# A change to a kernel

A Trainium2 kernel in raw Bass. Each change is traced through the code before it is run; then its result is given, and at the end why.

## The inputs

From the reference program:

~~~python
kernel_name = 'mk_gnn_ffn_d1_gnn_r8_44c1ef'
~~~

The reference program's inputs, by name, type and shape:

~~~text
x: float32 [6250, 256]
src: int32 [100000]
dst: int32 [100000]
edge_attr_64: float32 [100000, 64]
L0_gnn_W: float32 [256, 256]
L0_gnn_A: float32 [1, 576]
L0_ffn_Wr: float32 [256, 8]
L0_ffn_br: float32 [8]
L0_ffn_W1: float32 [8, 256, 256]
L0_ffn_b1: float32 [8, 256]
L0_ffn_g1: float32 [8, 256]
L0_ffn_be1: float32 [8, 256]
L0_ffn_m1: float32 [8, 256]
L0_ffn_v1: float32 [8, 256]
L0_ffn_W2: float32 [8, 256, 256]
L0_ffn_b2: float32 [8, 256]
L0_ffn_g2: float32 [8, 256]
L0_ffn_be2: float32 [8, 256]
L0_ffn_m2: float32 [8, 256]
L0_ffn_v2: float32 [8, 256]
L0_ffn_Wo: float32 [8, 256, 256]
L0_ffn_bo: float32 [8, 256]
~~~

## The kernel

This version passes the check below. Parts that the changes do not touch are left out, as marked.

~~~python
from contextlib import ExitStack
# ... lines 2 to 7 stand in the diff
ALU = mybir.AluOpType
ACT = mybir.ActivationFunctionType
# ... lines 10 to 15 stand in the diff
CAP = TILES * 128
ROW = F + 2
KC = F // 128
SPAN = 32
ROWS_D = EDGES // SPAN
PS = 125
CB = 5
# ... lines 23 to 28 stand in the diff
    1: [("nt0", 0)],
    2: [("scores", 0), ("nt1", 0)],
    3: [("nt2", 0), ("colmax", 0)],
# ... lines 32 to 35 left out
    8: [("aggregate", 0), ("nt2", 1), ("colmax", 1)],
# ... lines 37 to 39 left out
    13: [("aggregate", 1)],
# ... lines 41 to 44 left out
    19: [("turn_x", None)],
# ... lines 46 to 48 left out
    23: [("base", None)],
}
SLOTS = 24
def layer_order():
    out = []
    for n in range(EXPERTS + 2):
        for layer, e in ((1, n), (2, n - 1), (3, n - 2)):
            if 0 <= e < EXPERTS:
                out.append((layer, e))
    return out
LAYERS = layer_order()
def gnn_ffn_program(nc, x, src, dst, edge_attr, gnn_W, gnn_A, Wr, br, W1, b1, g1, be1, m1, v1,
                    W2, b2, g2, be2, m2, v2, Wo, bo, out):
    table = nc.dram_tensor("table", (NODES, ROW), F32, kind="Internal").ap()
    dst_rows = dst.rearrange("(r s) -> r s", s=SPAN)
    x_blocks = x.rearrange("(b p) f -> p b f", p=NB)
    table_blocks = table.rearrange("(b p) f -> p b f", p=NB)
    with ExitStack() as ctx:
        def sb(name, shape, dt=F32):
            return ctx.enter_context(nc.sbuf_tensor(name, shape, dt))
        def sem(name):
            return ctx.enter_context(nc.semaphore(name))
        def pair(name):
# ... lines 72 to 139 stand in the diff
        node6 = sb("node6", [NB, 6], BF16)
        spread = sb("spread", [128, TILES, 2])
        logit = sb("logit", [128, TILES])
        score = sb("score", [128, TILES])
# ... lines 144 to 150 stand in the diff
        lnmv = sb("lnmv", [NB, 2, 2])
# ... lines 152 to 169 stand in the diff
        p_mix = bank("p_mix")
        p_l1 = bank("p_l1")
        p_l2 = bank("p_l2")
        p_l3 = bank("p_l3")
        l_gnn = sem("l_gnn")
        l_dst = sem("l_dst")
# ... lines 176 to 181 stand in the diff
        awide_ready = sem("awide_ready")
        u_done = sem("u_done")
        gw_copied = sem("gw_copied")
        counts_ready = sem("counts_ready")
        counts_summed = sem("counts_summed")
        row_ready = sem("row_ready")
        window_loaded = sem("window_loaded")
# ... lines 189 to 194 left out
        bn_cols_ready = sem("bn_cols_ready")
        stats_ready = sem("stats_ready")
        std_ready = sem("std_ready")
        rstd_ready = sem("rstd_ready")
        table_rows = sem("table_rows")
        table_dots = sem("table_dots")
# ... lines 201 to 207 stand in the diff
        mine_ready = sem("mine_ready")
        colmax_ready = sem("colmax_ready")
        colmax_turned = sem("colmax_turned")
        node_ready = sem("node_ready")
        spread_done = sem("spread_done")
        score_ready = sem("score_ready")
# ... lines 214 to 219 stand in the diff
        projected = sem("projected")
        x1_ready = sem("x1_ready")
        moments_ready = sem("moments_ready")
# ... lines 223 to 228 stand in the diff
        r_exp_ready = sem("r_exp_ready")
        r_w_ready = sem("r_w_ready")
        w_turned = sem("w_turned")
        wT_ready = sem("wT_ready")
# ... lines 233 to 240 stand in the diff
        out_stored = sem("out_stored")
# ... lines 242 to 248 stand in the diff
                        experts(i - 1, *LAYERS[s])
# ... lines 250 to 255 stand in the diff
            group(GROUPS, False, True)
# ... lines 257 to 267 stand in the diff
            sp.dma_start(wr[:], Wr.rearrange("(c p) e -> p c e", p=128)).then_inc(l_small, 16)
            sp.dma_start(br_row[:], br.rearrange("(o e) -> o e", o=1)).then_inc(l_small, 16)
            sp.dma_start(bo_sb[:], bo).then_inc(l_small, 16)
            def store_rows(c, q, last=False):
                sp.wait_ge(table_dots, c + 1)
# ... lines 273 to 279 stand in the diff
                store_rows(CHUNKS - 2 + q, q, last=True)
            sp.wait_ge(starts_ready, 1)
            def load_edges(i, q):
                first = sp.value_load(starts[0:1, bass.ds(i * 2 + q, 1)], min_val=0, max_val=EDGES - CAP)
                for t, of in ((src_t, src), (dst_t, dst)):
# ... lines 285 to 291 stand in the diff
            def next_loads(i):
                for q in range(2):
                    sp.wait_ge(gathered[q], i * (16 * TILES))
# ... lines 295 to 307 stand in the diff
                store_out(i - 2)
            store_out(GROUPS - 2)
            store_out(GROUPS - 1)
            sp.wait_ge(out_stored, 16 * (GROUPS + 1))
        @block.gpsimd
        def _(pool):
            nc.gpsimd.memset(ones[:], 1.0)
            nc.gpsimd.memset(ident[:], 0.0)
# ... lines 316 to 341 stand in the diff
                        bass.IndirectOffsetOnAxis(ap=src_t[:, q, j:j + 1].bitcast(U32), axis=0)).then_inc(gathered[q], 16)
            for q in range(2):
                gather(0, q)
            with pool.Fori(1, GROUPS) as i:
# ... lines 346 to 348 left out
        def _(act):
            act.nop().then_inc(h1_ready, 1)
            act.nop().then_inc(h2_ready, 1)
            act.nop().then_inc(out_stored, 16)
            act.wait_ge(consts_ready, 1)
            act.wait_ge(l_bn, 160)
            for l in range(2):
                last = nc.scalar.activation(bn_tmp[:, l, :], bn_in[:, 5 * l + 4, :], ACT.Sqrt, bias=eps_bn[0:EXPERTS * KC, :])
            last.then_inc(bn_var_ready, 1)
            def table_chunk(c, q):
# ... lines 359 to 361 left out
                wait(act, table_stored[q], (c - q) * 8)
                for b in range(CB):
                    last = nc.scalar.activation(tr[:, q, b, 0:F], xc[:, q, b, :], ACT.Identity,
                                                bias=nmr[:, q, b:b + 1], scale=rstd[:, q, b:b + 1])
# ... lines 366 to 368 left out
            with act.Fori(1, CHUNKS // 2) as i:
                for q in range(2):
                    table_chunk(i * 2 + q, q)
            def attention(i, what, q):
                b = i * 2 + (q or 0)
                if what in ("nt0", "nt1", "nt2"):
                    r = int(what[2])
                    lo, hi = NT_ROUNDS[r]
                    act.wait_ge(nt_done, b * 3 + r + 1)
                    if r == 0:
                        wait(act, spread_done, b)
                    nc.scalar.activation(mine_T[:, lo:hi, :].rearrange("p j e -> p (j e)"),
                                         p_nt[(r) % 2][0:NB, 0:(hi - lo) * 128], ACT.Copy, bias=1.0, scale=-1.0).then_inc(mine_ready, 1)
                elif what == "weights":
# ... lines 383 to 388 stand in the diff
                elif what == "moments":
                    act.wait_ge(moments_ready, i + 1)
# ... lines 391 to 397 stand in the diff
                        last = nc.scalar.activation(r_exp[:, z, :], p_mix[0:NB, z * EXPERTS:(z + 1) * EXPERTS], ACT.Exp,
                                                    bias=r_negmax[:, z:z + 1], accum_out=r_sum[:, z:z + 1])
# ... lines 400 to 419 stand in the diff
        def _(v):
            V = nc.vector
# ... lines 422 to 428 stand in the diff
                    V.bn_stats(st6[:, q, b, :], xc[:, q, b, :])
                v.drain()
                for b in range(CB):
                    last = V.bn_aggr(mv[:, q, b, :], st6[:, q, b, :])
                last.then_inc(stats_ready, 1)
            def scale(c, q):
                v.wait_ge(std_ready, c + 1)
                V.reciprocal(rstd[:, q, :], std[:, q, :])
                v.drain()
                V.scalar_tensor_tensor(out=nmr[:, q, :], in0=mv[:, q, :, 0], scalar=-1.0, in1=rstd[:, q, :],
                                       op0=ALU.mult, op1=ALU.mult).then_inc(rstd_ready, 1)
# ... lines 440 to 448 stand in the diff
                V.tensor_copy(sdst[:, bass.ds(c * CB, CB)], dots[:, q, 1, :])
# ... lines 450 to 464 stand in the diff
            V.tensor_copy(row_i[:], row_f[:]).then_inc(row_ready, 1)
# ... lines 466 to 480 stand in the diff
                V.tensor_tensor(bn_rows[:, 2 * l + 1, :], bn_in[:, 5 * l, :], bn_in[:, 5 * l + 3, :], ALU.subtract)
                v.drain()
                V.tensor_tensor(bn_rows[:, 2 * l + 1, :], bn_rows[:, 2 * l + 1, :], bn_rows[:, 2 * l, :], ALU.mult)
                v.drain()
                last = V.tensor_tensor(bn_rows[:, 2 * l + 1, :], bn_rows[:, 2 * l + 1, :], bn_in[:, 5 * l + 2, :], ALU.add)
            last.then_inc(bn_rows_ready, 1)
            v.wait_ge(start_turned, 1)
            V.tensor_copy(starts[:], p_att[0:1, 64:64 + BLOCKS]).then_inc(starts_ready, 1)
            v.wait_ge(bn_turned, 1)
            V.tensor_copy(bn_cols.rearrange("p n k -> p (n k)"), p_l3[:, 0:4 * EXPERTS * KC]).then_inc(bn_cols_ready, 1)
            dot_rows(0, 0)
            with v.Fori(0, CHUNKS // 2 - 1) as i:
                for q in (1, 0):
                    c = i * 2 + (1 if q else 2)
                    scale(c, q)
                    stats(c + 1, 1 - q)
                    dot_rows(c, q)
            scale(CHUNKS - 1, 1)
# ... lines 499 to 502 left out
            V.tensor_tensor(sdst_r[:], sdst[:], sdst3[:, :, 0], ALU.subtract)
# ... lines 504 to 506 left out
            V.tensor_tensor(sdst_r[:], sdst_r[:], sdst3[:, :, 1], ALU.subtract)
            v.drain()
            V.tensor_copy(sdst3[:, :, 2], sdst_r[:])
# ... lines 510 to 533 stand in the diff
                    V.tensor_copy(node6[:, 0:3], sdst3[:, bass.ds(b, 1), :].rearrange("p o k -> p (o k)"))
                    v.drain()
                    V.tensor_tensor(node_t[:, 1:2], node_t[:, 0:1], sdst[:, bass.ds(b, 1)], ALU.add)
                    v.drain()
                    V.scalar_tensor_tensor(out=node_t[:, 2:3], in0=node_t[:, 1:2], scalar=ALPHA, in1=node_t[:, 1:2],
                                           op0=ALU.mult, op1=ALU.max)
# ... lines 540 to 542 left out
                    V.tensor_tensor(node_t[:, 3:4], node_t[:, 2:3], node6[:, 3:4], ALU.subtract)
# ... lines 544 to 546 left out
                    V.tensor_tensor(node6[:, 5:6], node_t[:, 3:4], node6[:, 4:5], ALU.subtract).then_inc(node_ready, 1)
                elif what == "spread":
                    v.wait_ge(spread_done, b + 1)
                    V.tensor_reduce(spread[:], p_att[:, 128:128 + 6 * TILES].rearrange("p (j v k) -> p j v k", v=2, k=3),
                                    AX.X, ALU.add)
                    v.drain()
                    V.tensor_tensor(logit[:], t_edge[:, q, :], spread[:, :, 0], ALU.add)
                    v.drain()
                    V.scalar_tensor_tensor(out=score[:], in0=logit[:], scalar=ALPHA, in1=logit[:], op0=ALU.mult, op1=ALU.max)
                    v.drain()
                    V.tensor_tensor(logit[:], score[:], spread[:, :, 1], ALU.subtract)
                    v.drain()
                    V.tensor_scalar(score[:], logit[:], 0.0, None, ALU.min).then_inc(score_ready, 1)
# ... lines 560 to 580 stand in the diff
                        V.bn_stats(ln6[:, z, :], x1[:, z, :])
                    v.drain()
                    for z in range(2):
                        last = V.bn_aggr(lnmv[:, z, :], ln6[:, z, :])
                    last.then_inc(moments_ready, 1)
                elif what == "normalise":
                    v.wait_ge(lnstd_ready, i + 1)
                    wait(v, x_turned, i)
                    V.reciprocal(lnr[:], lnstd[:])
                    v.drain()
# ... lines 591 to 596 stand in the diff
                                    negate=True).then_inc(negmax_ready, 1)
                elif what == "gates":
                    v.wait_ge(r_exp_ready, i + 1)
                    V.reciprocal(r_inv[:], r_sum[:])
                    v.drain()
                    for z in range(2):
                        last = V.tensor_scalar(r_w[:, z, :], r_exp[:, z, :], r_inv[:, z:z + 1], None, ALU.mult)
                    last.then_inc(r_w_ready, 1)
# ... lines 605 to 626 stand in the diff
            pe.wait_ge(consts_ready, 1)
            pe.wait_ge(l_gnn, 48)
            for k in range(KC):
                for c in range(KC):
                    o = (k * KC + c) * 128
                    last = T.transpose(p_l1[:, o:o + 128], gw[:, c, k * 128:(k + 1) * 128], ident[:])
            last.then_inc(gwT_done, 1)
            pe.wait_ge(awide_ready, 1)
            for s in range(2):
                for c in range(KC):
                    last = T.matmul(p_l2[:, s * F:(s + 1) * F], a_wide[:, s * KC + c, :], gw[:, c, :],
                                    start=(c == 0), stop=(c == KC - 1))
            last.then_inc(u_done, 1)
            pe.wait_ge(counts_ready, 1)
            T.matmul(p_att[0:BLOCKS, 0:1], below_n[:], ones[0:PS, 0:1], start=True, stop=True).then_inc(counts_summed, 1)
# ... lines 642 to 648 stand in the diff
            pe.wait_ge(gw_copied, 1)
# ... lines 650 to 656 stand in the diff
                    r = int(what[2])
                    lo, hi = NT_ROUNDS[r]
                    if r == 0:
                        pe.wait_ge(other_ready[q], i + 1)
                        wait(pe, mine_ready, b * 3)
# ... lines 662 to 668 stand in the diff
                    wait(pe, score_ready, b)
                    T.transpose(p_att[0:NB, 0:128], colmax[:], ident[:]).then_inc(colmax_turned, 1)
                elif what == "spread":
                    pe.wait_ge(mine_ready, b * 3 + 3)
                    pe.wait_ge(node_ready, b + 1)
                    for j in range(TILES):
                        last = T.matmul(p_att[:, 128 + 6 * j:134 + 6 * j], mine_T[:, j, :], node6[:], start=True, stop=True)
                    last.then_inc(spread_done, 1)
                elif what == "aggregate":
                    pe.wait_ge(wgt_ready, b + 1)
                    wait(pe, agg_ready, b)
                    for j in range(TILES):
                        last = T.matmul(p_agg[0:NB, 0:F + 1], wgt[:, j, :], rows[:, q, j, 0:F + 1], start=(j == 0), stop=(j == TILES - 1))
                    last.then_inc(agg_done, 1)
                elif what == "turn":
                    pe.wait_ge(agg_ready, b + 1)
                    if q == 0:
                        wait(pe, base_ready, i)
# ... lines 687 to 693 stand in the diff
                    for c in range(KC):
                        last = T.matmul(p_mix[0:NB, F:2 * F], aggT[:, c, :], gwT[:, c, :], start=(c == 0), stop=(c == KC - 1))
                    last.then_inc(projected, 1)
                elif what == "turn_x":
                    pe.wait_ge(xn_ready, i + 1)
                    pe.wait_ge(x1_ready, i * 2 + 2)
                    for c in range(KC):
                        for z in range(2):
                            o = (c * 2 + z) * NB
                            last = T.transpose(p_mix[:, o:o + NB], xn[:, z, c * 128:(c + 1) * 128], ident[0:NB, 0:NB])
                    last.then_inc(x_turned, 1)
                elif what == "route":
                    pe.wait_ge(xT_ready, i + 1)
# ... lines 707 to 713 stand in the diff
                    pe.wait_ge(r_w_ready, i + 1)
                    for z in range(2):
                        last = T.transpose(p_mix[0:EXPERTS, z * NB:(z + 1) * NB], r_w[:, z, :], ident[0:NB, 0:NB])
                    last.then_inc(w_turned, 1)
                elif what == "base":
                    pe.wait_ge(wT_ready, i + 1)
                    for z in range(2):
                        last = T.matmul(p_mix[0:NB, z * F:(z + 1) * F], r_wT[:, z * NB:(z + 1) * NB], bo_sb[:], start=True, stop=True)
                    last.then_inc(bias_done, 1)
            def experts(g, layer, e):
                n = g * EXPERTS + e
# ... lines 725 to 751 stand in the diff
        'L0_ffn_g1', 'L0_ffn_be1', 'L0_ffn_m1', 'L0_ffn_v1', 'L0_ffn_W2', 'L0_ffn_b2', 'L0_ffn_g2', 'L0_ffn_be2',
        'L0_ffn_m2', 'L0_ffn_v2', 'L0_ffn_Wo', 'L0_ffn_bo']
def kernel(**inputs):
# ... lines 755 to 763 left out
    out = nc.dram_tensor("out_dram", (NODES, F), F32, kind="ExternalOutput").ap()
# ... lines 765 to 767 left out
~~~

## The check

Each version is built for the chip and then run in the instruction-level simulator with its race detector on. The run must end, and the outputs must be finite and agree with the reference within bounds. A version can fail by a data race, a semaphore race, a deadlock, NaN or inf, wrong values, a read of memory that it has not written, or a refusal by the build. The simulator fills memory that was never written with NaN and refuses most reads of bytes that still belong to an earlier tile.

## Change 1, to the kernel above

~~~diff
--- before.py
+++ after.py
@@ -2,6 +2,7 @@
 import concourse.bass as bass
 from concourse import mybir
 F32 = mybir.dt.float32
+F32R = mybir.dt.float32r
 BF16 = mybir.dt.bfloat16
 I32 = mybir.dt.int32
 U32 = mybir.dt.uint32
@@ -10,6 +11,7 @@
 AX = mybir.AxisListType
 NODES, EDGES, F, EDIM, EXPERTS = 6250, 100000, 256, 64, 8
 NB = 125
+NB_HALF = (NB + 1) // 2
 BLOCKS = NODES // NB
 GROUPS = BLOCKS // 2
 TILES = 17
@@ -23,6 +25,9 @@
 CHUNKS = BLOCKS // CB
 ALPHA, LN_EPS, BN_EPS = 0.2, 1e-5, 1e-3
 FAR = 1e30
+HI, LO = 0, 1
+STAGED = 6
+PRODUCTS = ((HI, HI), (HI, LO), (LO, HI))
 NT_ROUNDS = [(0, 6), (6, 12), (12, 17)]
 STEPS = {
     0: [("edges", 0)],
@@ -72,68 +77,55 @@
             return [sem(f"{name}{q}") for q in range(2)]
         def bank(name, dt=F32):
             return ctx.enter_context(nc.psum_tensor(name, [128, 2048 // (2 if dt == BF16 else 4)], dt))
-        w1 = sb("w1", [128, EXPERTS * KC, F])
-        w2 = sb("w2", [128, EXPERTS * KC, F])
-        wo = sb("wo", [128, EXPERTS * KC, F])
-        gw = sb("gw", [128, KC, F])
+        w1 = sb("w1", [128, 2, EXPERTS * KC, F], F32R)
+        w2 = sb("w2", [128, 2, EXPERTS * KC, F], F32R)
+        wo = sb("wo", [128, 2, EXPERTS * KC, F], F32R)
         gwT = sb("gwT", [128, KC, F])
         a_cols = sb("a_cols", [128, 2 * KC])
-        a_wide = sb("a_wide", [128, 2 * KC, 128])
         a_e = sb("a_e", [128, EDIM])
-        u_rows = sb("u_rows", [128, 2, F])
         wr = sb("wr", [128, KC, EXPERTS])
         br_row = sb("br_row", [1, EXPERTS])
         bo_sb = sb("bo_sb", [EXPERTS, F])
-        bn_in = sb("bn_in", [EXPERTS * KC, 10, 128])
-        bn_tmp = sb("bn_tmp", [EXPERTS * KC, 2, 128])
-        bn_rows = sb("bn_rows", [EXPERTS * KC, 4, 128])
         bn_cols = sb("bn_cols", [128, 4, EXPERTS * KC])
         ident = sb("ident", [128, 128])
         ident_b = sb("ident_b", [128, 128], BF16)
         ones = sb("ones", [128, 128])
         eps_ln = sb("eps_ln", [128, 1])
         eps_bn = sb("eps_bn", [128, 1])
-        dst_all = sb("dst_all", [PS, EDGES // PS], I32)
         bound_row_i = sb("bound_row_i", [128, BLOCKS], I32)
         bound_row = sb("bound_row", [128, BLOCKS])
         bound_col_i = sb("bound_col_i", [BLOCKS, 1], I32)
         bound_col = sb("bound_col", [BLOCKS, 1])
-        below = sb("below", [PS, BLOCKS, EDGES // PS // SPAN])
         below_n = sb("below_n", [PS, BLOCKS])
         row_f = sb("row_f", [BLOCKS, 1])
         row_i = sb("row_i", [BLOCKS, 1], I32)
-        window = sb("window", [BLOCKS, SPAN], I32)
-        in_row = sb("in_row", [BLOCKS, SPAN])
         in_row_n = sb("in_row_n", [BLOCKS, 1])
         start_col = sb("start_col", [BLOCKS, 1])
         starts = sb("starts", [1, BLOCKS], I32)
-        st6 = sb("st6", [NB, 2, CB, 6])
         mv = sb("mv", [NB, 2, CB, 2])
         std = sb("std", [NB, 2, CB])
         rstd = sb("rstd", [NB, 2, CB])
         nmr = sb("nmr", [NB, 2, CB])
         dots = sb("dots", [NB, 2, 2, CB])
-        junk = sb("junk", [NB, 2, F])
         sdst = sb("sdst", [NB, BLOCKS])
         sdst_r = sb("sdst_r", [NB, BLOCKS])
         sdst3 = sb("sdst3", [NB, BLOCKS, 3], BF16)
-        ids_i = sb("ids_i", [128, 2 * NB], I32)
-        ids = sb("ids", [128, 2, NB])
-        two_blocks = sb("two_blocks", [128, NB])
+        node_ids = sb("node_ids", [128, NB, TILES], BF16)
+        block_base = sb("block_base", [128, 2])
+        two_blocks = sb("two_blocks", [128, 1])
+        dst_l = sb("dst_l", [128, TILES], BF16)
         src_t = sb("src_t", [128, 2, TILES], I32)
         dst_t = sb("dst_t", [128, 2, TILES], I32)
         attr = sb("attr", [128, 2, TILES, EDIM])
-        x_in = sb("x_in", [NB, 2, F])
         rows = sb("rows", [128, 2, TILES, ROW])
         early = rows.rearrange("p q j f -> p (q j f)")
         XC, TR = 2 * CB * F, 2 * CB * ROW
         xc = early[0:NB, 0:XC].rearrange("p (q b f) -> p q b f", q=2, b=CB)
         tr = early[0:NB, XC:XC + TR].rearrange("p (q b f) -> p q b f", q=2, b=CB)
-        prod = sb("prod", [128, TILES, EDIM])
         s_edge = sb("s_edge", [128, TILES])
         t_edge = sb("t_edge", [128, 2, TILES])
-        other = sb("other", [128, 2, TILES, NB], BF16)
-        masked = sb("masked", [128, TILES, NB])
+        other = sb("other", [128, 2, NB, TILES], BF16)
+        masked = sb("masked", [128, NB_HALF, TILES])
         colmax = sb("colmax", [128, NB])
         mine_T = sb("mine_T", [NB, TILES, 128], BF16)
         node_t = sb("node_t", [NB, 4])
@@ -144,7 +136,6 @@
         ex = sb("ex", [128, TILES])
         wgt = sb("wgt", [128, TILES, NB])
         den = sb("den", [NB, 2])
-        agg = sb("agg", [NB, F])
         aggT = sb("aggT", [128, KC, NB])
         x1 = sb("x1", [NB, 2, F])
         ln6 = sb("ln6", [NB, 2, 6])
@@ -152,18 +143,38 @@
         lnstd = sb("lnstd", [NB, 2])
         lnr = sb("lnr", [NB, 2])
         xn = sb("xn", [NB, 2, F])
-        xT = sb("xT", [128, KC, 2 * NB])
+        xT = sb("xT", [128, 2, KC, 2 * NB], F32R)
         r_negmax = sb("r_negmax", [NB, 2])
         r_exp = sb("r_exp", [NB, 2, EXPERTS])
         r_sum = sb("r_sum", [NB, 2])
         r_inv = sb("r_inv", [NB, 2])
         r_w = sb("r_w", [NB, 2, EXPERTS])
-        r_wT = sb("r_wT", [EXPERTS, 2 * NB])
+        r_wT = aggT.rearrange("p c n -> p (c n)")[0:EXPERTS, :]
         gate = sb("gate", [NB, 2, EXPERTS])
-        base = sb("base", [NB, 2, F])
-        h1 = sb("h1", [128, 2, KC, 2 * NB])
-        h2 = sb("h2", [128, 2, KC, 2 * NB])
+        agg = base = xn
+        h1 = sb("h1", [128, 2, 2, KC, 2 * NB], F32R)
+        h2 = sb("h2", [128, 2, 2, KC, 2 * NB], F32R)
+        h_mem = sb("h_mem", [128, 2, 512])
+        h_full = h_mem[:, :, 0:KC * 2 * NB].rearrange("p l (c n) -> p l c n", c=KC)
         acc = sb("acc", [NB, 2, F])
+        gw = h_mem[:, 0, :].rearrange("p (c f) -> p c f", c=KC)
+        a_wide = h_mem[:, 1, :].rearrange("p (k n) -> p k n", k=2 * KC)
+        junk = xn
+        w_staged = early[:, XC + TR:XC + TR + STAGED * KC * F].rearrange("p (n c f) -> p n c f", n=STAGED, c=KC)
+        ids_i = early[:, XC + TR:XC + TR + NB * TILES].bitcast(I32)
+        R = EXPERTS * KC
+        wgt_mem = wgt.rearrange("p j n -> p (j n)")
+        bn = wgt_mem[0:R, 0:16 * 128].rearrange("p (k n) -> p k n", n=128)
+        bn_in, bn_tmp, bn_rows = bn[:, 0:10], bn[:, 10:12], bn[:, 12:16]
+        st6 = wgt_mem[0:NB, 16 * 128:16 * 128 + 12 * CB].rearrange("p (q b k) -> p q b k", q=2, k=6)
+        masked_mem = masked.rearrange("p n j -> p (n j)")
+        SAMPLES = EDGES // PS // SPAN
+        HALF = BLOCKS * SAMPLES // 2
+        below = masked_mem[0:PS, 0:HALF].bitcast(BF16).rearrange("p (b n) -> p b n", b=BLOCKS)
+        window = masked_mem[0:BLOCKS, HALF:HALF + SPAN].bitcast(I32)
+        in_row = masked_mem[0:BLOCKS, HALF + SPAN:HALF + 2 * SPAN]
+        dst_all = mine_T.rearrange("p j e -> p (j e)")[0:PS, 0:2 * EDGES // PS].bitcast(I32)
+        u_rows = acc
         p_agg = bank("p_agg")
         p_nt = [bank("p_nt0", BF16), bank("p_nt1", BF16)]
         p_att = bank("p_att")
@@ -176,6 +187,8 @@
         l_bn = sem("l_bn")
         l_small = sem("l_small")
         l_w = sem("l_w")
+        w_hi_ready = sem("w_hi_ready")
+        w_split = sem("w_split")
         l_x = pair("l_x")
         consts_ready = sem("consts_ready")
         gwT_done = sem("gwT_done")
@@ -201,7 +214,7 @@
         table_stored = pair("table_stored")
         edges_loaded = pair("edges_loaded")
         x_loaded = pair("x_loaded")
-        ids_ready = pair("ids_ready")
+        products_ready = pair("products_ready")
         gathered = pair("gathered")
         other_ready = pair("other_ready")
         nt_done = sem("nt_done")
@@ -214,6 +227,7 @@
         exp_ready = sem("exp_ready")
         wgt_ready = sem("wgt_ready")
         agg_done = sem("agg_done")
+        den_ready = sem("den_ready")
         agg_ready = sem("agg_ready")
         agg_turned = sem("agg_turned")
         aggT_ready = sem("aggT_ready")
@@ -223,6 +237,7 @@
         lnstd_ready = sem("lnstd_ready")
         xn_ready = sem("xn_ready")
         x_turned = sem("x_turned")
+        xT_hi_ready = sem("xT_hi_ready")
         xT_ready = sem("xT_ready")
         routed = sem("routed")
         negmax_ready = sem("negmax_ready")
@@ -233,8 +248,12 @@
         bias_done = sem("bias_done")
         base_ready = sem("base_ready")
         l1_done = sem("l1_done")
+        h1_full = sem("h1_full")
+        h1_hi_ready = sem("h1_hi_ready")
         h1_ready = sem("h1_ready")
         l2_done = sem("l2_done")
+        h2_full = sem("h2_full")
+        h2_hi_ready = sem("h2_hi_ready")
         h2_ready = sem("h2_ready")
         l3_done = sem("l3_done")
         y_added = sem("y_added")
@@ -242,7 +261,7 @@
         def wait(eng, semaphore, value):
             if not isinstance(value, int) or value > 0:
                 eng.wait_ge(semaphore, value)
-        def over_groups(eng, attention, experts, slots=True):
+        def over_groups(eng, attention, experts, last_expert=None):
             def group(i, attend, expert):
                 for s in range(SLOTS):
                     if expert:
@@ -250,6 +269,8 @@
                     if attend:
                         for what, q in STEPS.get(s, []):
                             attention(i, what, q)
+                if expert and last_expert:
+                    last_expert(i - 1)
             group(0, True, False)
             with eng.Fori(1, GROUPS) as i:
                 group(i, True, True)
@@ -257,11 +278,11 @@
         block = ctx.enter_context(nc.Block())
         @block.sync
         def _(sp):
-            sp.dma_start(gw[:], gnn_W.rearrange("(c p) f -> p c f", p=128)).then_inc(l_gnn, 16)
+            sp.dma_start(gw, gnn_W.rearrange("(c p) f -> p c f", p=128)).then_inc(l_gnn, 16)
             sp.dma_start(a_cols[:], gnn_A[0, 0:2 * F].rearrange("(c p) -> p c", p=128), allow_slow_non_contiguous=True).then_inc(l_gnn, 16)
             sp.dma_start(a_e[:], gnn_A[0:1, 2 * F:2 * F + EDIM].broadcast_to([128, EDIM])).then_inc(l_gnn, 16)
             sp.dma_start(xc[:, 0], x_blocks[:, 0:CB, :]).then_inc(l_x[0], 16)
-            sp.dma_start(dst_all[:], dst.rearrange("(p n) -> p n", p=PS)).then_inc(l_dst, 16)
+            sp.dma_start(dst_all, dst.rearrange("(p n) -> p n", p=PS)).then_inc(l_dst, 16)
             sp.dma_start(xc[:, 1], x_blocks[:, CB:2 * CB, :]).then_inc(l_x[1], 16)
             for n, a in enumerate((b1, g1, be1, m1, v1, b2, g2, be2, m2, v2)):
                 sp.dma_start(bn_in[:, n, :], a.rearrange("e (c p) -> (e c) p", p=128)).then_inc(l_bn, 16)
@@ -273,7 +294,12 @@
                 sp.dma_start(table_blocks[:, bass.ds(c * CB, CB), :], tr[:, q]).then_inc(table_stored[q], 16)
                 if not last:
                     sp.dma_start(xc[:, q], x_blocks[:, bass.ds(c * CB + 2 * CB, CB), :]).then_inc(l_x[q], 16)
+            sp.wait_ge(consts_ready, 1)
             with sp.Fori(0, CHUNKS // 2 - 1) as i:
+                sp.wait_ge(w_split, i * STAGED)
+                for n in range(STAGED):
+                    w, k = (W1, W2, Wo)[n % 3], n // 3
+                    sp.dma_start(w_staged[:, n], w[bass.ds(i * 2 + k, 1)].rearrange("e (c p) f -> p (e c) f", p=128)).then_inc(l_w, 16)
                 for q in range(2):
                     store_rows(i * 2 + q, q)
             for q in range(2):
@@ -285,7 +311,7 @@
                     sp.dma_start(t[:, q, :], of[bass.ds(first, CAP)].rearrange("(p j) -> p j", j=TILES)).then_inc(edges_loaded[q], 16)
                 sp.dma_start(attr[:, q], edge_attr[bass.ds(first, CAP), :].rearrange("(p j) d -> p j d", j=TILES)).then_inc(edges_loaded[q], 16)
             def load_x(i, q):
-                sp.dma_start(x_in[:, q, :], x[bass.ds(i * (2 * NB) + q * NB, NB), :]).then_inc(x_loaded[q], 16)
+                sp.dma_start(x1[:, q, :], x[bass.ds(i * (2 * NB) + q * NB, NB), :]).then_inc(x_loaded[q], 16)
             def store_out(g):
                 sp.wait_ge(y_added, g * EXPERTS + EXPERTS + 1)
                 sp.dma_start(out[bass.ds(g * (2 * NB), 2 * NB), :].rearrange("(q p) f -> p q f", p=NB), acc[:]).then_inc(out_stored, 16)
@@ -295,13 +321,12 @@
                     sp.wait_ge(other_ready[q], i)
                     load_edges(i, q)
                 for q in range(2):
-                    sp.wait_ge(x1_ready, i * 2 - 1 + q)
+                    if q == 0:
+                        sp.wait_ge(base_ready, i)
                     load_x(i, q)
             for q in range(2):
                 load_edges(0, q)
                 load_x(0, q)
-            for t, w in ((w1, W1), (w2, W2), (wo, Wo)):
-                sp.dma_start(t[:], w.rearrange("e (c p) f -> p (e c) f", p=128)).then_inc(l_w, 16)
             next_loads(1)
             with sp.Fori(2, GROUPS) as i:
                 next_loads(i)
@@ -316,26 +341,41 @@
             nc.gpsimd.memset(eps_ln[:], LN_EPS)
             nc.gpsimd.memset(eps_bn[:], BN_EPS)
             nc.gpsimd.memset(two_blocks[:], float(2 * NB))
+            for q in range(2):
+                nc.gpsimd.memset(block_base[:, q:q + 1], float(NB * q - 2 * NB))
             nc.gpsimd.iota(bound_row_i[:], pattern=[[NB, BLOCKS]], base=0, channel_multiplier=0)
             nc.gpsimd.iota(bound_col_i[:], pattern=[[0, 1]], base=0, channel_multiplier=NB)
-            nc.gpsimd.iota(ids_i[:], pattern=[[1, 2 * NB]], base=0, channel_multiplier=0)
+            nc.gpsimd.iota(ids_i, pattern=[[1, NB], [0, TILES]], base=0, channel_multiplier=0)
             pool.drain()
             nc.gpsimd.affine_select(out=ident[:], in_=ident[:], compare_op=ALU.not_equal, fill=1.0, base=0,
                                     pattern=[[-1, 128]], channel_multiplier=1)
             nc.gpsimd.tensor_copy(bound_row[:], bound_row_i[:])
             nc.gpsimd.tensor_copy(bound_col[:], bound_col_i[:])
-            nc.gpsimd.tensor_scalar(ids.rearrange("p q n -> p (q n)"), ids_i[:], float(-2 * NB), None, ALU.add)
+            nc.gpsimd.tensor_copy(node_ids.rearrange("p n j -> p (n j)"), ids_i)
             pool.drain()
             nc.gpsimd.tensor_copy(ident_b[:], ident[:]).then_inc(consts_ready, 1)
+            def split_weights(i):
+                for n in range(STAGED):
+                    pool.wait_ge(l_w, i * (16 * STAGED) + 16 * STAGED)
+                    w, k = (w1, w2, wo)[n % 3], n // 3
+                    e = bass.ds(i * (2 * KC) + k * KC, KC)
+                    nc.gpsimd.tensor_copy(w[:, HI, e], w_staged[:, n]).then_inc(w_hi_ready, 1)
+                    pool.wait_ge(w_hi_ready, i * STAGED + n + 1)
+                    nc.gpsimd.tensor_tensor(w[:, LO, e], w_staged[:, n], w[:, HI, e].bitcast(F32), ALU.subtract).then_inc(w_split, 1)
             pool.wait_ge(row_ready, 1)
-            nc.gpsimd.indirect_dma_start(window[:], None, dst_rows, bass.IndirectOffsetOnAxis(ap=row_i[:].bitcast(U32), axis=0)).then_inc(window_loaded, 16)
+            nc.gpsimd.indirect_dma_start(window, None, dst_rows, bass.IndirectOffsetOnAxis(ap=row_i[:].bitcast(U32), axis=0)).then_inc(window_loaded, 16)
+            with pool.Fori(0, EXPERTS // 2) as i:
+                split_weights(i)
+            pool.wait_ge(w_split, 3 * EXPERTS)
             for q in range(2):
                 pool.wait_ge(table_stored[q], 16 * (CHUNKS // 2))
             def gather(i, q):
                 wait(pool, other_ready[q], i)
+                pool.wait_ge(edges_loaded[q], i * 48 + 48)
+                nc.gpsimd.tensor_tensor(block_base[:, q:q + 1], block_base[:, q:q + 1], two_blocks[:], ALU.add)
                 wait(pool, agg_done, i * 2 + q - 1)
-                pool.wait_ge(edges_loaded[q], i * 48 + 48)
-                nc.gpsimd.tensor_tensor(ids[:, q, :], ids[:, q, :], two_blocks[:], ALU.add).then_inc(ids_ready[q], 1)
+                nc.gpsimd.tensor_tensor(attr[:, q], attr[:, q], a_e[:].unsqueeze(1).broadcast_to([128, TILES, EDIM]),
+                                        ALU.mult).then_inc(products_ready[q], 1)
                 for j in range(TILES):
                     nc.gpsimd.indirect_dma_start(
                         rows[:, q, j, :], None, table,
@@ -383,6 +423,10 @@
                     act.wait_ge(score_ready, b + 1)
                     wait(act, wgt_ready, b)
                     nc.scalar.activation(ex[:], score[:], ACT.Exp).then_inc(exp_ready, 1)
+                elif what == "aggregate":
+                    act.wait_ge(den_ready, b + 1)
+                    wait(act, agg_turned, b)
+                    nc.scalar.activation(agg[:, q, :], p_agg[0:NB, 0:F], ACT.Copy, scale=den[:, 1:2]).then_inc(agg_ready, 1)
                 elif what == "turn":
                     act.wait_ge(agg_turned, b + 1)
                     nc.scalar.activation(aggT.rearrange("p c n -> p (c n)"), p_mix[:, 0:KC * NB], ACT.Copy).then_inc(aggT_ready, 1)
@@ -391,7 +435,7 @@
                     nc.scalar.activation(lnstd[:], lnmv[:, :, 1], ACT.Sqrt, bias=eps_ln[0:NB, :]).then_inc(lnstd_ready, 1)
                 elif what == "turn_x":
                     act.wait_ge(x_turned, i + 1)
-                    nc.scalar.activation(xT.rearrange("p c n -> p (c n)"), p_mix[:, 0:KC * 2 * NB], ACT.Copy).then_inc(xT_ready, 1)
+                    nc.scalar.activation(xT[:, HI].rearrange("p c n -> p (c n)"), p_mix[:, 0:KC * 2 * NB], ACT.Copy).then_inc(xT_hi_ready, 1)
                 elif what == "route":
                     act.wait_ge(negmax_ready, i + 1)
                     for z in range(2):
@@ -400,20 +444,22 @@
                     last.then_inc(r_exp_ready, 1)
                 elif what == "turn_w":
                     act.wait_ge(w_turned, i + 1)
-                    nc.scalar.activation(r_wT[:], p_mix[0:EXPERTS, 0:2 * NB], ACT.Copy).then_inc(wT_ready, 1)
+                    nc.scalar.activation(r_wT, p_mix[0:EXPERTS, 0:2 * NB], ACT.Copy).then_inc(wT_ready, 1)
             def experts(g, layer, e):
                 n = g * EXPERTS + e
                 if layer == 3:
                     return
-                done, bank_, h, ready = ((l1_done, p_l1, h1, h1_ready), (l2_done, p_l2, h2, h2_ready))[layer - 1]
+                done, bank_, h, full, hi_ready, lo_ready = ((l1_done, p_l1, h1, h1_full, h1_hi_ready, h1_ready),
+                                                            (l2_done, p_l2, h2, h2_full, h2_hi_ready, h2_ready))[layer - 1]
+                act.wait_ge(lo_ready, n + 1)
                 act.wait_ge(done, n + 1)
-                if False:
-                    act.wait_ge(bn_cols_ready, 1)
                 for m in range(KC):
                     k = e * KC + m
-                    last = nc.scalar.activation(h[:, e % 2, m, :], bank_[:, m * 2 * NB:(m + 1) * 2 * NB], ACT.Relu,
+                    last = nc.scalar.activation(h_full[:, layer - 1, m, :], bank_[:, m * 2 * NB:(m + 1) * 2 * NB], ACT.Relu,
                                                 bias=bn_cols[:, 2 * layer - 1, k:k + 1], scale=bn_cols[:, 2 * layer - 2, k:k + 1])
-                last.then_inc(ready, 1)
+                last.then_inc(full, 1)
+                act.wait_ge(full, n + 1)
+                nc.scalar.activation(h[:, e % 2, HI], h_full[:, layer - 1], ACT.Copy).then_inc(hi_ready, 1)
             act.wait_ge(bn_cols_ready, 1)
             over_groups(act, attention, experts)
         @block.vector
@@ -422,7 +468,7 @@
             v.nop().then_inc(y_added, 1)
             V.memset(tr[:, :, :, F:F + 1], 1.0)
             v.wait_ge(l_gnn, 48)
-            V.tensor_copy(a_wide[:], a_cols[:].unsqueeze(2).broadcast_to([128, 2 * KC, 128])).then_inc(awide_ready, 1)
+            V.tensor_copy(a_wide, a_cols[:].unsqueeze(2).broadcast_to([128, 2 * KC, 128])).then_inc(awide_ready, 1)
             def stats(c, q):
                 v.wait_ge(l_x[q], (c - q) * 8 + 16)
                 for b in range(CB):
@@ -440,9 +486,9 @@
             def dot_rows(c, q):
                 v.wait_ge(table_rows, c + 1)
                 for b in range(CB):
-                    V.tensor_tensor_reduce(junk[:, 0, :], tr[:, q, b, 0:F], u_rows[0:NB, 0, :], 1.0, 0.0, ALU.mult, ALU.add,
+                    V.tensor_tensor_reduce(junk[:, 0, :], tr[:, q, b, 0:F], u_rows[:, 0, :], 1.0, 0.0, ALU.mult, ALU.add,
                                            dots[:, q, 0, b:b + 1])
-                    V.tensor_tensor_reduce(junk[:, 1, :], tr[:, q, b, 0:F], u_rows[0:NB, 1, :], 1.0, 0.0, ALU.mult, ALU.add,
+                    V.tensor_tensor_reduce(junk[:, 1, :], tr[:, q, b, 0:F], u_rows[:, 1, :], 1.0, 0.0, ALU.mult, ALU.add,
                                            dots[:, q, 1, b:b + 1])
                     v.drain()
                 V.tensor_copy(tr[:, q, :, F + 1], dots[:, q, 0, :]).then_inc(table_dots, 1)
@@ -450,15 +496,14 @@
             stats(0, 0)
             v.wait_ge(l_dst, 16)
             v.wait_ge(consts_ready, 1)
-            n_s = EDGES // PS // SPAN
-            V.tensor_tensor(below[:], dst_all.rearrange("p (n s) -> p n s", s=SPAN)[:, :, 0].unsqueeze(1).broadcast_to([PS, BLOCKS, n_s]),
-                            bound_row[0:PS, :].unsqueeze(2).broadcast_to([PS, BLOCKS, n_s]), ALU.is_lt)
-            v.drain()
-            V.tensor_reduce(below_n[:], below[:], AX.X, ALU.add).then_inc(counts_ready, 1)
+            V.tensor_tensor(below, dst_all.rearrange("p (n s) -> p n s", s=SPAN)[:, :, 0].unsqueeze(1).broadcast_to([PS, BLOCKS, SAMPLES]),
+                            bound_row[0:PS, :].unsqueeze(2).broadcast_to([PS, BLOCKS, SAMPLES]), ALU.is_lt)
+            v.drain()
+            V.tensor_reduce(below_n[:], below, AX.X, ALU.add).then_inc(counts_ready, 1)
             v.wait_ge(gwT_done, 1)
             V.tensor_copy(gwT.rearrange("p c f -> p (c f)"), p_l1[:, :]).then_inc(gw_copied, 1)
             v.wait_ge(u_done, 1)
-            V.tensor_copy(u_rows.rearrange("p s f -> p (s f)"), p_l2[:, :])
+            V.tensor_copy(u_rows.rearrange("p s f -> p (s f)"), p_l2[0:NB, :])
             v.wait_ge(counts_summed, 1)
             V.tensor_scalar(row_f[:], p_att[0:BLOCKS, 0:1], -1.0, 0.0, ALU.add, ALU.max)
             v.drain()
@@ -466,15 +511,15 @@
             scale(0, 0)
             stats(1, 1)
             v.wait_ge(window_loaded, 16)
-            V.tensor_scalar(in_row[:], window[:], bound_col[:, 0:1], None, ALU.is_lt)
-            v.drain()
-            V.tensor_reduce(in_row_n[:], in_row[:], AX.X, ALU.add)
+            V.tensor_scalar(in_row, window, bound_col[:, 0:1], None, ALU.is_lt)
+            v.drain()
+            V.tensor_reduce(in_row_n[:], in_row, AX.X, ALU.add)
             v.drain()
             V.scalar_tensor_tensor(out=start_col[:], in0=row_f[:], scalar=float(SPAN), in1=in_row_n[:], op0=ALU.mult, op1=ALU.add)
             v.drain()
             V.tensor_scalar(start_col[:], start_col[:], float(EDGES - CAP), None, ALU.min).then_inc(start_ready, 1)
             v.wait_ge(bn_var_ready, 1)
-            V.reciprocal(bn_tmp[:], bn_tmp[:])
+            V.reciprocal(bn_tmp, bn_tmp)
             v.drain()
             for l in range(2):
                 V.tensor_tensor(bn_rows[:, 2 * l, :], bn_in[:, 5 * l + 1, :], bn_tmp[:, l, :], ALU.mult)
@@ -510,24 +555,26 @@
             def attention(i, what, q):
                 b = i * 2 + (q or 0)
                 if what == "edges":
-                    v.drain()
-                    v.wait_ge(edges_loaded[q], i * 48 + 48)
-                    V.tensor_tensor(prod[:], attr[:, q], a_e[:].unsqueeze(1).broadcast_to([128, TILES, EDIM]), ALU.mult)
-                    v.drain()
-                    V.tensor_reduce(s_edge[:], prod[:], AX.X, ALU.add)
-                    v.wait_ge(ids_ready[q], i + 1)
+                    v.wait_ge(products_ready[q], i + 1)
+                    V.tensor_scalar(dst_l[:], dst_t[:, q, :], block_base[:, q:q + 1], None, ALU.subtract)
+                    V.tensor_reduce(s_edge[:], attr[:, q], AX.X, ALU.add)
+                    v.drain()
                     wait(v, nt_done, (b - 1) * 3)
-                    V.tensor_tensor(other[:, q], dst_t[:, q, :].unsqueeze(2).broadcast_to([128, TILES, NB]),
-                                    ids[:, q, :].unsqueeze(1).broadcast_to([128, TILES, NB]), ALU.not_equal).then_inc(other_ready[q], 1)
+                    V.tensor_tensor(other[:, q], dst_l[:].unsqueeze(1).broadcast_to([128, NB, TILES]), node_ids[:],
+                                    ALU.not_equal).then_inc(other_ready[q], 1)
                 elif what == "scores":
-                    v.drain()
+                    v.wait_ge(other_ready[q], i + 1)
                     v.wait_ge(gathered[q], i * (16 * TILES) + 16 * TILES)
                     V.tensor_tensor(t_edge[:, q, :], rows[:, q, :, F + 1], s_edge[:], ALU.add)
                     v.drain()
-                    V.scalar_tensor_tensor(out=masked[:], in0=other[:, q], scalar=-FAR,
-                                           in1=t_edge[:, q, :].unsqueeze(2).broadcast_to([128, TILES, NB]), op0=ALU.mult, op1=ALU.add)
-                    v.drain()
-                    V.tensor_reduce(colmax[:], masked.rearrange("p j n -> p n j"), AX.X, ALU.max).then_inc(colmax_ready, 1)
+                    for lo, hi in ((0, NB_HALF), (NB_HALF, NB)):
+                        V.scalar_tensor_tensor(out=masked[:, 0:hi - lo], in0=other[:, q, lo:hi], scalar=-FAR,
+                                               in1=t_edge[:, q, :].unsqueeze(1).broadcast_to([128, hi - lo, TILES]), op0=ALU.mult, op1=ALU.add)
+                        v.drain()
+                        last = V.tensor_reduce(colmax[:, lo:hi], masked[:, 0:hi - lo], AX.X, ALU.max)
+                        if lo == 0:
+                            v.drain()
+                    last.then_inc(colmax_ready, 1)
                 elif what == "nodemax":
                     v.wait_ge(colmax_turned, b + 1)
                     V.tensor_reduce(node_t[:, 0:1], p_att[0:NB, 0:128], AX.X, ALU.max)
@@ -560,21 +607,18 @@
                 elif what == "weights":
                     v.wait_ge(exp_ready, b + 1)
                     wait(v, agg_done, b)
-                    V.scalar_tensor_tensor(out=wgt[:], in0=other[:, q], scalar=0.0,
+                    V.scalar_tensor_tensor(out=wgt[:], in0=other[:, q].rearrange("p n j -> p j n"), scalar=0.0,
                                            in1=ex[:].unsqueeze(2).broadcast_to([128, TILES, NB]),
                                            op0=ALU.is_equal, op1=ALU.mult).then_inc(wgt_ready, 1)
                 elif what == "aggregate":
                     v.wait_ge(agg_done, b + 1)
-                    wait(v, agg_turned, b)
                     V.tensor_scalar(den[:, 0:1], p_agg[0:NB, F:F + 1], 1e-30, None, ALU.max)
                     v.drain()
-                    V.reciprocal(den[:, 1:2], den[:, 0:1])
-                    v.drain()
-                    V.tensor_scalar(agg[:], p_agg[0:NB, 0:F], den[:, 1:2], None, ALU.mult).then_inc(agg_ready, 1)
+                    V.reciprocal(den[:, 1:2], den[:, 0:1]).then_inc(den_ready, 1)
                 elif what == "project":
                     v.wait_ge(projected, b + 1)
                     v.wait_ge(x_loaded[q], i * 16 + 16)
-                    V.tensor_tensor(x1[:, q, :], p_mix[0:NB, F:2 * F], x_in[:, q, :], ALU.add).then_inc(x1_ready, 1)
+                    V.tensor_tensor(x1[:, q, :], p_mix[0:NB, F:2 * F], x1[:, q, :], ALU.add).then_inc(x1_ready, 1)
                 elif what == "moments":
                     v.drain()
                     for z in range(2):
@@ -591,6 +635,10 @@
                     for z in range(2):
                         last = V.tensor_scalar(xn[:, z, :], x1[:, z, :], lnmv[:, z, 0:1], lnr[:, z:z + 1], ALU.subtract, ALU.mult)
                     last.then_inc(xn_ready, 1)
+                elif what == "turn_x":
+                    v.wait_ge(xT_hi_ready, i + 1)
+                    V.tensor_tensor(xT[:, LO].rearrange("p c n -> p (c n)"), p_mix[:, 0:KC * 2 * NB],
+                                    xT[:, HI].rearrange("p c n -> p (c n)").bitcast(F32), ALU.subtract).then_inc(xT_ready, 1)
                 elif what == "route":
                     v.wait_ge(routed, i + 1)
                     V.tensor_reduce(r_negmax[:], p_mix[0:NB, 0:2 * EXPERTS].rearrange("p (q e) -> p q e", q=2), AX.X, ALU.max,
@@ -605,22 +653,29 @@
                 elif what == "base":
                     v.wait_ge(bias_done, i + 1)
                     V.tensor_tensor(base[:], p_mix[0:NB, :].rearrange("p (q f) -> p q f", q=2), x1[:], ALU.add).then_inc(base_ready, 1)
-            def experts(g, layer, e):
-                if layer != 3:
+            def add_layer(g, layer, e):
+                n = g * EXPERTS + e
+                if layer < 3:
+                    h, hi_ready, ready = ((h1, h1_hi_ready, h1_ready), (h2, h2_hi_ready, h2_ready))[layer - 1]
+                    v.wait_ge(hi_ready, n + 1)
+                    V.tensor_tensor(h[:, e % 2, LO], h_full[:, layer - 1], h[:, e % 2, HI].bitcast(F32), ALU.subtract).then_inc(ready, 1)
                     return
-                n = g * EXPERTS + e
                 if e == 0:
-                    v.drain()
                     V.tensor_copy(gate[:], r_w[:])
-                v.drain()
-                if e == 0:
+                    v.drain()
                     v.wait_ge(out_stored, g * 16 + 16)
                 v.wait_ge(l3_done, n + 1)
                 for z in range(2):
                     last = V.scalar_tensor_tensor(out=acc[:, z, :], in0=p_l3[0:NB, z * F:(z + 1) * F], scalar=gate[:, z, e:e + 1],
                                                   in1=(base if e == 0 else acc)[:, z, :], op0=ALU.mult, op1=ALU.add)
                 last.then_inc(y_added, 1)
-            over_groups(v, attention, experts)
+            def experts(g, layer, e):
+                s = LAYERS.index((layer, e))
+                if s > 0:
+                    add_layer(g, *LAYERS[s - 1])
+            def last_expert(g):
+                add_layer(g, *LAYERS[-1])
+            over_groups(v, attention, experts, last_expert)
         @block.tensor
         def _(pe):
             T = nc.tensor
@@ -642,7 +697,6 @@
             pe.wait_ge(start_ready, 1)
             T.matmul(p_att[0:1, 64:64 + BLOCKS], start_col[:], ident[0:BLOCKS, 0:BLOCKS], start=True, stop=True).then_inc(start_turned, 1)
             pe.wait_ge(bn_rows_ready, 1)
-            R = EXPERTS * KC
             for n in range(4):
                 last = T.transpose(p_l3[:, n * R:(n + 1) * R], bn_rows[:, n, :], ident[0:R, 0:R])
             last.then_inc(bn_turned, 1)
@@ -650,7 +704,6 @@
             pe.wait_ge(starts_ready, 1)
             pe.wait_ge(bn_cols_ready, 1)
             pe.wait_ge(l_small, 48)
-            pe.wait_ge(l_w, 48)
             def attention(i, what, q):
                 b = i * 2 + (q or 0)
                 if what in ("nt0", "nt1", "nt2"):
@@ -662,7 +715,7 @@
                     if r == 2:
                         pe.wait_ge(mine_ready, b * 3 + 1)
                     for j in range(lo, hi):
-                        last = T.transpose(p_nt[r % 2][0:NB, (j - lo) * 128:(j - lo + 1) * 128], other[:, q, j, :], ident_b[:])
+                        last = T.transpose(p_nt[r % 2][0:NB, (j - lo) * 128:(j - lo + 1) * 128], other[:, q, :, j], ident_b[:])
                     last.then_inc(nt_done, 1)
                 elif what == "colmax":
                     pe.wait_ge(colmax_ready, b + 1)
@@ -687,7 +740,7 @@
                     else:
                         pe.wait_ge(x1_ready, b)
                     for c in range(KC):
-                        last = T.transpose(p_mix[:, c * NB:(c + 1) * NB], agg[:, c * 128:(c + 1) * 128], ident[0:NB, 0:NB])
+                        last = T.transpose(p_mix[:, c * NB:(c + 1) * NB], agg[:, q, c * 128:(c + 1) * 128], ident[0:NB, 0:NB])
                     last.then_inc(agg_turned, 1)
                 elif what == "project":
                     pe.wait_ge(aggT_ready, b + 1)
@@ -707,7 +760,9 @@
                     for z in range(2):
                         o = p_mix[0:NB, z * EXPERTS:(z + 1) * EXPERTS]
                         for c in range(KC):
-                            T.matmul(o, xT[:, c, z * NB:(z + 1) * NB], wr[:, c, :], start=(c == 0), stop=False)
+                            for part in (HI, LO):
+                                T.matmul(o, xT[:, part, c, z * NB:(z + 1) * NB].bitcast(F32), wr[:, c, :],
+                                         start=(c == 0 and part == HI), stop=False)
                         last = T.matmul(o, ones[0:1, 0:NB], br_row[:], start=False, stop=True)
                     last.then_inc(routed, 1)
                 elif what == "turn_w":
@@ -725,27 +780,31 @@
                 if layer == 1:
                     if e == 0:
                         pe.wait_ge(xT_ready, g + 1)
+                        pe.wait_ge(w_split, 3 * EXPERTS)
                     pe.wait_ge(h1_ready, n + 1)
                     for m in range(KC):
                         for c in range(KC):
-                            last = T.matmul(p_l1[:, m * 2 * NB:(m + 1) * 2 * NB], w1[:, e * KC + c, m * 128:(m + 1) * 128], xT[:, c, :],
-                                            start=(c == 0), stop=(c == KC - 1))
+                            for a, b in PRODUCTS:
+                                last = T.matmul(p_l1[:, m * 2 * NB:(m + 1) * 2 * NB], w1[:, a, e * KC + c, m * 128:(m + 1) * 128], xT[:, b, c, :],
+                                                start=(c == 0 and (a, b) == PRODUCTS[0]), stop=(c == KC - 1 and (a, b) == PRODUCTS[-1]))
                     last.then_inc(l1_done, 1)
                 elif layer == 2:
                     pe.wait_ge(h2_ready, n + 1)
                     pe.wait_ge(h1_ready, n + 2)
                     for m in range(KC):
                         for c in range(KC):
-                            last = T.matmul(p_l2[:, m * 2 * NB:(m + 1) * 2 * NB], w2[:, e * KC + c, m * 128:(m + 1) * 128], h1[:, e % 2, c, :],
-                                            start=(c == 0), stop=(c == KC - 1))
+                            for a, b in PRODUCTS:
+                                last = T.matmul(p_l2[:, m * 2 * NB:(m + 1) * 2 * NB], w2[:, a, e * KC + c, m * 128:(m + 1) * 128], h1[:, e % 2, b, c, :],
+                                                start=(c == 0 and (a, b) == PRODUCTS[0]), stop=(c == KC - 1 and (a, b) == PRODUCTS[-1]))
                     last.then_inc(l2_done, 1)
                 else:
                     pe.wait_ge(y_added, n + 1)
                     pe.wait_ge(h2_ready, n + 2)
                     for z in range(2):
                         for c in range(KC):
-                            last = T.matmul(p_l3[0:NB, z * F:(z + 1) * F], h2[:, e % 2, c, z * NB:(z + 1) * NB], wo[:, e * KC + c, :],
-                                            start=(c == 0), stop=(c == KC - 1))
+                            for a, b in PRODUCTS:
+                                last = T.matmul(p_l3[0:NB, z * F:(z + 1) * F], h2[:, e % 2, a, c, z * NB:(z + 1) * NB], wo[:, b, e * KC + c, :],
+                                                start=(c == 0 and (a, b) == PRODUCTS[0]), stop=(c == KC - 1 and (a, b) == PRODUCTS[-1]))
                     last.then_inc(l3_done, 1)
             over_groups(pe, attention, experts)
 _INS = ['x', 'src', 'dst', 'edge_attr_64', 'L0_gnn_W', 'L0_gnn_A', 'L0_ffn_Wr', 'L0_ffn_br', 'L0_ffn_W1', 'L0_ffn_b1',
~~~

### Trace

1. Hunks in order.
   - Constants: `F32R`, `NB_HALF` = 63, `STAGED` = 6, `PRODUCTS`.
   - Buffers: weights, `xT`, `h1`, `h2` gain HI/LO halves in F32R. Setup buffers become views of `rows`, `wgt`, `masked`, `mine_T`, `h_mem`, `acc`, `xn`. `agg = base = xn`, and `r_wT` views `aggT`.
   - Semaphores added: `w_hi_ready`, `w_split`, `products_ready`, `den_ready`, `xT_hi_ready`, and full/hi pairs for h1 and h2.
   - SP stages weights in the chunk loop and loads x into `x1` after `base_ready`.
   - Pool builds `node_ids`, splits weights, and multiplies `attr` in place.
   - ACT writes `agg`, then h_full and HI. V writes LO and does its expert work one slot late. PE runs three products.

2. Do the views fit?
   - `rows` holds 2*17*258 = 8772 words. XC+TR = 2560+2580 = 5140. `w_staged` adds 3072, giving 8212; `ids_i` adds 2125.
   - `wgt` holds 2125 words. bn takes 2048 and st6 60, giving 2108.
   - `masked` holds 63*17 = 1071 words. HALF = 50*25/2 = 625, plus 64 gives 689.
   - `mine_T` has 2176 bf16 per partition; 1600 are used.
   - `h_mem` rows of 512 hold `gw` (2*256) and `a_wide` (4*128). All fit.

3. Space in bytes per partition.
   - Weights 98304.
   - `gwT` to `starts` 5808, total 104112.
   - mv to sdst3 980, total 105092.
   - `node_ids` to `dst_t` 4568, total 109660.
   - `attr` 8704 and `rows` 35088, total 153452.
   - `s_edge` to `mine_T` 17840, total 171292.
   - `node_t` to `gate` 18268, total 189560.
   - h1, h2, h_mem, acc 22144, total 211704.
   - The Trainium skill's SBUF page gives about 208 KiB usable, 212992. If each tensor is rounded up to 32 bytes, about 1096 more gives 212800, still inside. The margin is small, but the sum fits.

4. Do staged weights overwrite something live? `ids_i` is read by the `node_ids` copy, then `pool.drain()`, then `consts_ready`, on which SP waits. SP makes four trips (CHUNKS//2-1 = 4) and loads 6 pieces each. Trip 0 brings `l_w` to 96, and Pool waits `i*96+96`. Trip 1 waits `w_split` 6; trip 3 waits 18. The final value 24 equals `3*EXPERTS`, on which both Pool and PE wait. Trip 1 of SP needs Pool past `window_loaded`, which needs V's `row_ready`; V reaches that with only the first x chunk, `gw` and `dst_all`, all issued before the loop. No cycle arises. Pool's LO subtraction reads HI only after `pool.wait_ge(w_hi_ready, ...)`.

5. Do the gathers overwrite setup data? Pool waits `w_split` 24 and both `table_stored` counts of 80 first. All `xc` and `tr` reads precede the last stores through `table_dots`.

6. Other setup views. `h_full` is first written after `l1_done`, later in PE order than the reads of `gw` and `a_wide`. V writes `wgt` only after `bn_turned`. ACT writes `mine_T` after `nt_done`, which follows V's `other_ready` and so V's read of `dst_all`. `u_rows` in `acc` is last read in V's setup, and `junk` in `xn` is last written there. These orders hold.

7. Node mask. `block_base` starts at 125q-250; group 0 gives 125q, group 24 gives 6000+125q. Integer differences up to 256 are exact in bf16, and larger ones round to values of at least 256, so none falls falsely into 0..124. Could Pool change `block_base` too early? It waits `other_ready[q]` ≥ i, after V's read in group i-1. `products_ready` sits on the next Pool instruction; each core finishes its share of the add before that of the multiply, and the increment needs all cores. `a_e` is covered through `row_ready`, since V waited `l_gnn` 48.

8. In-place `attr`: DMA, then `edges_loaded` 48(i+1), then Pool multiply, `products_ready`, V reduce, `other_ready`, next DMA. V drains between `dst_l` and its use. `scores` writes 63 then 62 columns of `masked`, with a drain between write and reduce both times.

9. Is the `agg`/`base`/`xn` alias racy? ACT writes `agg[:, 0]` of group g+1 after `den_ready`, which V raises at slot 8. The last read of group g's `base` is layer (3,0), index 5, done by V at slot 6. V's order closes it. `xn` is written after both `x1_ready`, hence after both `agg_turned`. `base` is written after `bias_done`, behind PE's `turn_x`. `agg[:, 0]` and `agg[:, 1]` differ in bytes.

10. `p_agg`: V reads column F, raises `den_ready`, then ACT reads the bank; PE's next aggregate waits `agg_ready` b. `den` is not rewritten before the following `agg_done`. `r_wT` over `aggT`: ACT writes it after `w_turned`, later than the projection reads; the next `aggT` write follows `agg_turned`, later on PE than the base matmuls.

11. `x1`: the load for group i waits `base_ready` i, so `base` has consumed group i-1. SP loads edges before that wait. The out store of group i-2 follows, and V's `out_stored` wait for group g needs SP past its `base_ready` and `y_added` waits, already raised. SP does not deadlock.

12. `xT`: ACT copies HI from `p_mix`, V waits `xT_hi_ready` and then reads the same bank; PE waits `xT_ready`. Layer (1,7) is index 18, before `turn_x` at 19, so the old `xT` has been read. Routing uses HI+LO as fp32, with start only on the first product.

13. Expert handshake. For n = 0, ACT's nop makes `h1_ready` 1; PE runs, ACT raises full and hi, V makes it 2. The nop and V's increment are ordered by that chain. For n = 1, PE index 1 needs `h1_ready` 2, from V's experts at slot 1, which need only slot 0 attention and ACT's slot 0. A middle trip: (2,1) at index 4 needs (1,1), done by V at slot 2. The tail: (3,7) at index 23 needs `y_added` for (3,6), index 22, done by V's experts at slot 23, and h2 for (2,7), done at slot 22. Then `last_expert` adds (3,7). No wait loops back.

14. Removed drains in the expert add. For e > 0 `acc` was written under `y_added`; PE waited for that before raising `l3_done`, on which V waits. For e = 0 the gate copy is followed by `v.drain()`. h slots e % 2 are safe since PE's (2,e-2) precedes (1,e) and (3,e-2) precedes (2,e).

15. Legality. Every F32R operand is written as F32R and both matmul operands are F32R. A column of 250 outputs, and 512 per bank, respect the bank. Stationary width 125 in F32R is not something the Trainium skill forbids. `ACT.Copy` with a [P,1] scale is an ordinary scale operand. The `iota` with two pattern dims writes 2125 elements into a flat view; the counts agree.

16. Weighing: no certain fault is found. The residual risks are the build's treatment of F32R, the flat `iota`, and the narrow space margin. The riskiest new access is ACT's write of `agg` over `base`, closed by `act.wait_ge(den_ready, b + 1)` with V's slot order. The forecast is a pass.

Verdict before the run: it passes the check (chance of passing: 80 in 100).

### Result

The version passed the check.

## Why change 1 passed

A near version failed with a data race:

~~~text
RaceCondition: Single-core race (core 0)
WRITE(rows) without proper synchronization with prior op READ(rows) which is Pool instruction #69, but this WRITE is only synchronized with Pool instructions through #68. The current op is SDMA packets on SWDGE queue 0 (qPoolDynamic) engines 0,1,2,3,4,5,6,7,8,9,10,11,12,13,14,15 (#30 on engine 0).
Prior Instruction I-426 :  PL TensorTensor out=[dt.float32r@wo_set:R[Pool_tmp_427][[8192, 128], [1, 512]]] in=[dt.float32@rows_set+7700:[[8772, 128], [1, 512]], dt.float32@wo_set:R[Pool_tmp_421][[8192, 128], [1, 512]]] op=AluOpType.subtract  update:S[w_split]++1
[cut]
~~~

From that version to this one:

~~~diff
--- before.py
+++ after.py
@@ -367,4 +367,5 @@
             with pool.Fori(0, EXPERTS // 2) as i:
                 split_weights(i)
+            pool.wait_ge(w_split, 3 * EXPERTS)
             for q in range(2):
                 pool.wait_ge(table_stored[q], 16 * (CHUNKS // 2))
~~~

The place most easily broken is the reuse of `rows`. `w_staged` lies over it from word 5140 to 8212. The last Pool read is the LO subtraction of piece 5, which starts at word 5140 + 5·512 = 7700. The gathers then overwrite `rows[:, q, j, :]` by DMA.

In the near version Pool waited on `w_hi_ready`, which covers the HI copy before that subtraction. It never waited on the subtraction's own `w_split` increment. The `table_stored` waits cover `tr`, not this read. The message shows this: the prior read is a `TensorTensor` subtract at `rows_set+7700` with `update:S[w_split]++1`, and the write on `qPoolDynamic` is synchronized only through Pool #68, while the read is #69.

The added `pool.wait_ge(w_split, 3 * EXPERTS)` waits for 24, which is 4 trips times 6 pieces, so every staged read is complete before a gather is issued. The rule, from the message and the code, is that Pool program order does not order an SDMA write after an earlier Pool read. A wait on that read's completion does, and so does an explicit drain. The GPSIMD page agrees in that an instruction's completion gates only what waits on its semaphore.

The alias of `agg` and `base` holds too: the last `base` read is at V's slot 6 and `den_ready` comes at slot 8.

On a chip. No chip run of this version is shown, and a pass in the simulator leaves that open.

The trace in hindsight. The forecast was right. Step 5 decided it: it puts `w_split` 24 before the gathers, though it does not name the subtraction at word 7700, and step 16 ranks the `agg` alias as riskier.

Step 4 is false in "Trip 1 of SP needs Pool past `window_loaded`". Pool waits only on `row_ready` and then issues the window DMA; V waits on `window_loaded`. Its list of the loads that V needs for `row_ready` is also short: V waits `l_gnn` 48, which takes in `a_cols` and `a_e`. Those are issued before the loop as well, so the conclusion of no cycle still stands.

The recounted space total of 211704 agrees. The pass settles step 16's doubts about F32R, the flat `iota` and space for the build and the simulator only.

To carry over. When setup data is overlaid on a buffer that a DMA later fills, check that the DMA's issuing queue waits on the completion of the last read of the overlay, even if that read ran on the same engine. A wait on the instruction just before it is not enough.
